# A change to a kernel

A Trainium2 kernel in Tile for eight cores. Each change is traced through the code before it is run; then its result is given, and at the end why.

## The inputs

From the reference program:

~~~python
kernel_name = 'mk_adj_resnorm_d4_adj_r2_d05767'
~~~

The reference program's inputs, by name, type and shape, before any split over the cores:

~~~text
x: bfloat16 [4096, 128]
adj: bfloat16 [4096, 4096]
L0_gnn_kernel: bfloat16 [128, 128]
L0_gnn_bias: bfloat16 [128]
L0_gnn_beta: bfloat16 [4096]
L1_gnn_W: bfloat16 [128, 256]
L1_gnn_b: bfloat16 [128]
L2_gnn_W: bfloat16 [128, 128]
L2_gnn_b: bfloat16 [128]
L2_gnn_gamma: bfloat16 [128]
L2_gnn_beta: bfloat16 [128]
L3_gnn_W_self: bfloat16 [128, 128]
L3_gnn_W_neigh: bfloat16 [128, 128]
~~~

## The kernel

This version passes the check below.

~~~python
from contextlib import ExitStack
import concourse.bass as bass
import concourse.tile as tile
from concourse import mybir
from concourse.masks import make_identity
BF = mybir.dt.bfloat16
F32 = mybir.dt.float32
ACT = mybir.ActivationFunctionType
ALU = mybir.AluOpType
AX = mybir.AxisListType
ENG = mybir.EngineType
R8 = ("core_a", "core_b", "hbm")
NQ = 4
NR = 8
EPS = 1e-5
SLOPE = 0.2
def input_shard_spec():
    return {"adj": (R8, None), "L0_gnn_beta": (R8,)}
def kernel(tc, ins, outs):
    nc = tc.nc
    with ExitStack() as st:
        st.enter_context(tc.manual_schedule(engines={ENG.PE, ENG.DVE, ENG.Activation}))
        body(nc, tc, ins, outs[0], st)
def body(nc, tc, ins, out, st):
    adj, x, beta0 = ins["adj"], ins["x"], ins["L0_gnn_beta"]
    cst = st.enter_context(tc.sbuf_pool(name="cst", bufs=1))
    big = st.enter_context(tc.sbuf_pool(name="big", bufs=1))
    wk = st.enter_context(tc.sbuf_pool(name="wk", bufs=3))
    pt = st.enter_context(tc.psum_pool(name="pt", bufs=2))
    pagg = st.enter_context(tc.psum_pool(name="pagg", bufs=1))
    py = st.enter_context(tc.psum_pool(name="py", bufs=2))
    xg = [[big.tile([128, NR, 128], BF, name=f"xg{l}_{q}") for q in range(NQ)] for l in range(1, 4)]
    xo = big.tile([128, NR, NQ, 128], BF, name="xo")
    stats_all = big.tile([128, NR, 9], F32, name="stats_all")
    adjT = [big.tile([128, NQ, 8, 128], BF, name=f"adjT{m}") for m in range(4)]
    def aT_chunk(q, k, r):
        return adjT[r // 2][:, q, (r % 2) * 4 + k, :]
    def aT_rows(k, r, p0, n):
        return adjT[r // 2][:, :, (r % 2) * 4 + k, p0:p0 + n].rearrange("j q p -> j p q")
    pieces = [(q, 0) for q in range(4)] + [(q, m) for m in (1, 2, 3) for q in range(3)] + [(3, m) for m in (1, 2, 3)]
    warm = cst.tile([128, 128], BF, name="warm")
    nc.vector.memset(warm[:], 0.0)
    eps_t = cst.tile([128, 1], F32, name="eps_t")
    nc.vector.memset(eps_t[:], EPS)
    row0 = cst.tile([128, 128], BF, name="row0")
    b1 = cst.tile([128, 128], BF, name="b1")
    for t in (row0, b1):
        nc.vector.memset(t[:], 0.0)
    nc.vector.memset(row0[0:1, :], 1.0)
    sq0 = cst.tile([128, 1], F32, name="sq0")
    nc.scalar.activation(out=sq0[:], in_=eps_t[:], func=ACT.Sqrt)
    ident = cst.tile([128, 128], BF, name="ident")
    make_identity(nc, ident[:])
    x_own = cst.tile([128, NQ, 128], BF, name="x_own")
    x_all = [big.tile([128, 2, NQ, 128], BF, name=f"x_all{m}") for m in range(4)]
    beta_c = cst.tile([128, NQ], BF, name="beta_c")
    bias_bc = cst.tile([128, 128], BF, name="bias_bc")
    gb = cst.tile([128, 3], BF, name="gb")
    adj_sb, wts = {}, {}
    adjv = adj.rearrange("(p q) j -> p q j", q=NQ)
    xv = x.rearrange("(r p q) f -> p r q f", p=128, q=NQ)
    def load(dst, src):
        nc.sync.dma_start(out=dst, in_=src)
    def load_adj(qs, ms):
        t = big.tile([128, len(qs), len(ms) * 1024], BF, name=f"adj{qs[0]}_{ms[0]}")
        src = adjv[:, qs[0]:qs[-1] + 1, ms[0] * 1024:(ms[-1] + 1) * 1024]
        parts = 2 if not adj_sb else 1
        for i in range(parts):
            cols = bass.ts(i, len(ms) * 1024 // parts)
            load(t[:, :, cols], src[:, :, cols])
        for i, q in enumerate(qs):
            for j, m in enumerate(ms):
                adj_sb[q, m] = t[:, i, bass.ts(j, 1024)]
    def load_x(m):
        load(x_all[m][:], xv[:, 2 * m:2 * m + 2])
    def load_w(nm):
        wts[nm] = cst.tile(list(ins[nm].shape), BF, name="w_" + nm)
        load(wts[nm][:], ins[nm][:, :])
    pid = nc.sync.partition_id()
    loaded = []
    for q, m in pieces:
        load_adj((q,), (m,))
        if m not in loaded and (q, m) != (0, 0):
            load_x(m)
            loaded.append(m)
        if (q, m) == (1, 1):
            load_w("L0_gnn_kernel")
        if (q, m) == (2, 2):
            load(x_own[:], x[bass.ds(pid * 512, 512), :].rearrange("(p q) f -> p q f", q=NQ))
            load(bias_bc[:], ins["L0_gnn_bias"][None, :].to_broadcast([128, 128]))
            load(beta_c[:], beta0.rearrange("(p q) -> p q", q=NQ))
    load_w("L1_gnn_W")
    load(b1[0:1, :], ins["L1_gnn_b"][None, :])
    load_w("L2_gnn_W")
    load_w("L3_gnn_W_self")
    load_w("L3_gnn_W_neigh")
    with nc.allow_non_contiguous_dma(reason="three 128-element vectors"):
        load(gb[:, 0:1], ins["L2_gnn_gamma"][:, None])
        load(gb[:, 1:2], ins["L2_gnn_beta"][:, None])
        load(gb[:, 2:3], ins["L2_gnn_b"][:, None])
    cc = st.enter_context(tc.collective(
        replica_groups=[list(range(8))],
        shared_outs=[t[:] for l in xg for t in l] + [xo[:]] + [stats_all[:]], sems=18))
    sems = cc.sems
    dcopy = lambda o, i: nc.vector.tensor_copy(out=o, in_=i)
    acopy = lambda o, i: nc.scalar.copy(out=o, in_=i)
    def transp(dst, src, eng, in_py=False):
        p = py.tile([128, 1024], BF, name="y") if in_py else pt.tile([128, 1024], BF, name="ptr")
        nc.tensor.transpose(p[:, :128], src, ident[:])
        eng(dst, p[:, :128])
    def keep_warm(n):
        p = pagg.tile([128, 128], F32, name="agg2")
        for i in range(n):
            nc.tensor.matmul(p[:], lhsT=warm[:], rhs=warm[:], start=True, stop=True)
    xa = [big.tile([128, 8, 130], BF, name=f"xa{m}") for m in range(4)]
    xa_own = cst.tile([128, NQ, 130], BF, name="xa_own")
    for t in xa + [xa_own]:
        nc.vector.memset(t[:, :, 128:129], 1.0)
    aN = [cst.tile([128, 128], BF, name=f"aN{q}")[:] for q in range(NQ)]
    sc = cst.tile([128, 2, NQ], F32, name="sc")
    scb = cst.tile([128, NQ, 2], F32, name="scb")
    deg = cst.tile([128, NQ], F32, name="deg")
    inv0 = cst.tile([128, NQ], F32, name="inv0")
    xb0 = [cst.tile([128, 128], F32, name=f"xb0_{q}")[:] for q in range(NQ)]
    dbeta = [cst.tile([128, 128], BF, name=f"dbeta{q}")[:] for q in range(NQ)]
    aT = [cst.tile([128, 128], BF, name=f"aT{q}")[:] for q in range(NQ)]
    xn = [[cst.tile([128, 128], BF, name=f"xn{l}_{q}")[:] for q in range(NQ)] for l in range(1, 4)]
    xn.append([cst.tile([128, 128], BF, name=f"xn4_{q}")[:] for q in range(NQ)])
    xT2 = cst.tile([128, 128, NQ], BF, name="xT2")
    xT = {1: [cst.tile([128, 128], BF, name=f"xT1_{q}")[:] for q in range(NQ)], 2: [xT2[:, :, q] for q in range(NQ)]}
    cen = cst.tile([128, 128], BF, name="cen")
    nm0 = cst.tile([128, NQ], F32, name="nm0")
    W0c = cst.tile([128, 128], BF, name="W0c")
    W0t = cst.tile([128, 128], BF, name="W0t")
    W1T = cst.tile([128, 2, 128], BF, name="W1T")
    W3c = [cst.tile([128, 128], BF, name=f"W3c{i}") for i in range(2)]
    def T(q, k, before=None):
        p = pt.tile([128, 1024], BF, name="ptr")
        av = adj_sb[q, k].rearrange("i (r p k) -> i r k p", p=128, k=4)
        for rr in range(2):
            for kk in range(4):
                nc.tensor.transpose(p[:, bass.ts(rr * 4 + kk, 128)], av[:, rr, kk], ident[:])
        if before:
            before()
        nc.vector.tensor_copy(out=adjT[k][:, q].rearrange("j c i -> j (c i)"), in_=p[:])
    ps = {}
    def augment(m):
        dcopy(xa[m][:, :, 0:128], x_all[m][:].rearrange("p r q f -> p (r q) f"))
    def A0(q, k):
        if k == 0:
            ps[0, q] = pagg.tile([128, 129], F32, name=f"agg{q}")
        for c in range(8):
            nc.tensor.matmul(ps[0, q][:], lhsT=aT_chunk(q, c % 4, 2 * k + c // 4), rhs=xa[k][:, c, 0:129], start=k == 0 and c == 0, stop=False)
        if k == 3:
            nc.tensor.matmul(ps[0, q][:], lhsT=dbeta[q], rhs=xa_own[:, q, 0:129], start=False, stop=True)
    def evac(l, q):
        acopy(aT[q], ps[l, q][:])
    def send(l, q):
        dst, s = xg[l - 1][q], sems[(l - 1) * 4 + q]
        cc.remote_dma_broadcast_einops(dst[:], xw2[q] if l == 2 else xn[l - 1][q], remote_sem=s, repeat="R p f -> S p R f")
        cc.wait_inc(s, 16, acquire=[dst[:]])
    t_, mv_, sd_ = {}, {}, {}
    bs_ = {}
    def ln_bs(l, q):
        bs_[l, q] = cst.tile([128, 6], F32, name=f"ln_s{l}_{q}")
        nc.vector.bn_stats(out=bs_[l, q][:], in_=t_[l, q][:])
    def ln_ba(l, q):
        mv_[l, q] = cst.tile([128, 2], F32, name=f"ln_mv{l}_{q}")
        nc.vector.bn_aggr(out=mv_[l, q][:], in_=bs_[l, q][:])
    def ln_stats(l, q):
        ln_bs(l, q)
        ln_ba(l, q)
    def ln_sd(l, q):
        sd_[l, q] = cst.tile([128, 1], F32, name=f"ln_sd{l}_{q}")
        if l == 1:
            nc.scalar.activation(out=sd_[l, q][:], in_=mv_[l, q][:, 1:2], func=ACT.Sqrt, bias=eps_t[:], scale=1.0)
        else:
            sq = wk.tile([128, 128], BF, name="ln_sq")
            ss = wk.tile([128, 1], F32, name="ln_ss")
            nc.scalar.activation(out=sq[:], in_=t_[l, q][:], func=ACT.Square, accum_out=ss[:])
            nc.scalar.activation(out=sd_[l, q][:], in_=ss[:], func=ACT.Sqrt, bias=eps_t[:], scale=1.0 / 128)
    def ln_out(l, q, eng=nc.vector):
        rs = sc[:, 0, q:q + 1] if l == 2 else cst.tile([128, 1], F32, name=f"ln_rs{l}_{q}")[:]
        nc.vector.reciprocal(out=rs, in_=sd_[l, q][:])
        if l == 1:
            eng.tensor_scalar(out=xn[l][q], in0=t_[l, q][:], scalar1=mv_[l, q][:, 0:1], scalar2=rs, op0=ALU.subtract, op1=ALU.mult)
        elif eng is nc.scalar:
            eng.mul(out=xn[l][q], in_=t_[l, q][:], mul=rs)
        else:
            eng.tensor_scalar(out=xn[l][q], in0=t_[l, q][:], scalar1=rs, scalar2=None, op0=ALU.mult)
    y_ = {}
    def new_y(l, q):
        y_[l, q] = py.tile([128, 128], F32, name="y")
        return y_[l, q]
    def new_t(l, q):
        t_[l, q] = cst.tile([128, 128], F32, name=f"t{l}_{q}")
        return t_[l, q]
    def deg_of(q):
        nc.vector.reciprocal(out=inv0[:, q:q + 1], in_=ps[0, q][:, 128:129])
    def y0(q):
        nc.tensor.matmul(new_y(0, q)[:], lhsT=aT[q], rhs=W0c[:], start=True, stop=True)
    def t0(q):
        deg_of(q)
        nc.vector.scalar_tensor_tensor(out=new_t(0, q)[:], in0=y_[0, q][:], scalar=inv0[:, q:q + 1], in1=xb0[q], op0=ALU.mult, op1=ALU.add)
    def ownT(l, q, eng=acopy):
        transp(xT[l][q], xn[l - 1][q], eng)
    def A(l, q, ks, rs=range(NR)):
        for k in ks:
            if (l, q) not in ps:
                ps[l, q] = pagg.tile([128, 128], F32, name=f"agg{q}")
                seen[l, q] = 0
            for r in rs:
                nc.tensor.matmul(ps[l, q][:], lhsT=xg[l - 1][k][:, r, :], rhs=aT_chunk(q, k, r),
                                 start=seen[l, q] == 0, stop=seen[l, q] == 31)
                seen[l, q] += 1
    seen = {}
    def own0(q):
        junk = wk.tile([128, 128], F32, name="junk")
        nc.scalar.activation(out=junk[:], in_=xb0[q], func=ACT.Copy, scale=-1.0 / 128, accum_out=nm0[:, q:q + 1])
    perm = cst.tile([128, NQ, 128], BF, name="perm")
    mask = cst.tile([128, 2, NQ], F32, name="mask")
    def make_perm():
        nc.gpsimd.tensor_copy(out=perm[:].rearrange("p b (a q) -> p (b a) q", q=NQ), in_=ident[:].unsqueeze(2).to_broadcast([128, 128, NQ]))
        for i in range(2):
            nc.vector.reduce_sum(out=mask[:, i], in_=ident[:].rearrange("p (g q) -> p q g", q=NQ), axis=AX.X)
    keep_warm(20)
    make_perm()
    first = [pieces.index((0, m)) for m in range(4)]
    def aN_of(q):
        acopy(aN[q], ps[0, q][:, 0:128])
    def aT_of(q):
        transp(aT[q], aN[q], acopy, in_py=True)
    for s in range(12):
        T(*pieces[s], (lambda: augment(first.index(s))) if s in first[1:] else None)
        if s == 0:
            augment(0)
        if s == 1:
            keep_warm(2)
        if s:
            A0(*pieces[s - 1])
        if s == 5:
            nc.vector.tensor_scalar(out=cen[:], in0=ident[:], scalar1=-1.0 / 128, scalar2=None, op0=ALU.add)
        if s == 8:
            transp(W0t[:], wts["L0_gnn_kernel"][:], acopy, in_py=True)
        if s == 9:
            p = py.tile([128, 128], F32, name="y")
            nc.tensor.matmul(p[:], lhsT=W0t[:], rhs=cen[:], start=True, stop=True)
            acopy(W0c[:], p[:])
        if s == 10:
            nc.gpsimd.tensor_copy(out=xa_own[:, :, 0:128], in_=x_own[:])
            for q in range(NQ):
                nc.gpsimd.tensor_add(out=xb0[q], in0=x_own[:, q], in1=bias_bc[:])
                own0(q)
            for q in range(NQ):
                nc.gpsimd.tensor_scalar(out=xb0[q], in0=xb0[q], scalar1=nm0[:, q:q + 1], scalar2=None, op0=ALU.add)
        if s >= 10:
            for q in (2 * s - 20, 2 * s - 19):
                nc.vector.tensor_scalar(out=dbeta[q], in0=ident[:], scalar1=beta_c[:, q:q + 1], scalar2=None, op0=ALU.mult)
    aN_of(0)
    T(2, 3)
    aT_of(0)
    A0(1, 3)
    y0(0)
    aN_of(1)
    def tail0(q):
        t0(q)
        ln_sd(0, q)
    T(3, 1, lambda: t0(0))
    aT_of(1)
    ln_sd(0, 0)
    A0(2, 3)
    y0(1)
    aN_of(2)
    def before32():
        t0(1)
        aT_of(2)
        ln_out(0, 0, nc.scalar)
        send(1, 0)
    T(3, 2, before32)
    ln_sd(0, 1)
    A0(3, 1)
    y0(2)
    def before33():
        t0(2)
        ln_out(0, 1, nc.scalar)
        send(1, 1)
    T(3, 3, before33)
    ln_sd(0, 2)
    A0(3, 2)
    A(1, 0, (0,))
    A0(3, 3)
    ln_out(0, 2, nc.scalar)
    send(1, 2)
    aN_of(3)
    A(1, 1, (0,))
    aT_of(3)
    A(1, 0, (1,), range(7))
    y0(3)
    A(1, 0, (1,), range(7, 8))
    t0(3)
    ln_sd(0, 3)
    ln_out(0, 3)
    send(1, 3)
    A(1, 1, (1,))
    A(1, 2, (0,))
    ownT(1, 0)
    W2c = cst.tile([128, 128], BF, name="W2c")
    p = py.tile([128, 128], F32, name="y")
    nc.tensor.matmul(p[:], lhsT=cen[:], rhs=wts["L2_gnn_W"][:], start=True, stop=True)
    acopy(W2c[:], p[:])
    A(1, 3, (0,))
    ownT(1, 1)
    A(1, 0, (2,))
    ownT(1, 2)
    for h in range(2):
        transp(W1T[:, h], wts["L1_gnn_W"][:, bass.ts(h, 128)], acopy, in_py=True)
    A(1, 1, (2,))
    ownT(1, 3)
    def y1(q):
        y = new_y(1, q)
        nc.tensor.matmul(y[:], lhsT=row0[:], rhs=b1[:], start=True, stop=False)
        nc.tensor.matmul(y[:], lhsT=xT[1][q], rhs=W1T[:, 0], start=False, stop=False)
        nc.tensor.matmul(y[:], lhsT=aT[q], rhs=W1T[:, 1], start=False, stop=True)
    xw2 = [cst.tile([128, 128], BF, name=f"xw2_{q}")[:] for q in range(NQ)]
    t1T = [cst.tile([128, 128], BF, name=f"t1T{q}")[:] for q in range(NQ)]
    def t1_T(q):
        transp(t1T[q], t_[1, q][:], acopy)
    def w2(q):
        nc.tensor.matmul(new_y(2, q)[:], lhsT=t1T[q], rhs=W2c[:], start=True, stop=True)
    def out1(q):
        rs = cst.tile([128, 1], F32, name=f"ln_rs1_{q}")
        nc.vector.reciprocal(out=rs[:], in_=sd_[1, q][:])
        nc.vector.tensor_scalar(out=xw2[q], in0=y_[2, q][:], scalar1=rs[:], scalar2=None, op0=ALU.mult)
        send(2, q)
        rs1[q] = rs
    rs1 = {}
    def xn2_of(q):
        nc.vector.tensor_scalar(out=xn[1][q], in0=t_[1, q][:], scalar1=mv_[1, q][:, 0:1], scalar2=rs1[q][:], op0=ALU.subtract, op1=ALU.mult)
    def t1(q):
        t_[1, q] = cst.tile([128, 128], BF, name=f"t1_{q}")
        nc.vector.scalar_tensor_tensor(out=t_[1, q][:], in0=y_[1, q][:], scalar=0.0, in1=xn[0][q], op0=ALU.max, op1=ALU.add)
    A(1, 0, (3,))
    evac(1, 0)
    A(1, 1, (3,))
    evac(1, 1)
    y1(0)
    t1(0)
    ln_stats(1, 0)
    A(1, 2, (1,))
    t1_T(0)
    ln_sd(1, 0)
    y1(1)
    t1(1)
    A(1, 2, (2,), range(6))
    w2(0)
    out1(0)
    A(1, 2, (2,), range(6, 8))
    t1_T(1)
    ln_stats(1, 1)
    xn2_of(0)
    A(1, 2, (3,))
    evac(1, 2)
    w2(1)
    ln_sd(1, 1)
    out1(1)
    A(1, 3, (1,))
    y1(2)
    t1(2)
    ln_stats(1, 2)
    xn2_of(1)
    A(1, 3, (2,))
    A(1, 3, (3,), range(5))
    t1_T(2)
    A(1, 3, (3,), range(5, 8))
    evac(1, 3)
    ln_sd(1, 2)
    A(2, 0, (0,), range(3))
    w2(2)
    out1(2)
    A(2, 0, (0,), range(3, 8))
    y1(3)
    t1(3)
    ln_stats(1, 3)
    xn2_of(2)
    A(2, 0, (1,))
    A(2, 1, (0,), range(4))
    t1_T(3)
    ln_sd(1, 3)
    A(2, 1, (0,), range(4, 8))
    A(2, 1, (1,), range(2))
    w2(3)
    out1(3)
    xn2_of(3)
    degc = cst.tile([128, NQ], F32, name="degc")
    nc.vector.reciprocal(out=deg[:], in_=inv0[:])
    nc.vector.tensor_sub(out=deg[:], in0=deg[:], in1=beta_c[:])
    nc.vector.tensor_scalar(out=degc[:], in0=deg[:], scalar1=1.0, scalar2=None, op0=ALU.max)
    nc.vector.reciprocal(out=sc[:, 1], in_=degc[:])
    ownT(2, 0)
    A(2, 1, (1,), range(2, 8))
    ownT(2, 1)
    A(2, 0, (2,))
    A(2, 1, (2,))
    ownT(2, 2)
    A(2, 2, (0, 1))
    ownT(2, 3)
    hs = wk.tile([128, 9], F32, name="hs")
    hs3 = wk.tile([128, 18], F32, name="hs3")
    hmv3 = wk.tile([128, 2], F32, name="hmv3")
    nc.vector.memset(hs[:, 0:1], 384.0)
    h_sb = cst.tile([128, 512], F32, name="h_sb")
    gam = cst.tile([128, 3], F32, name="gam")
    dcopy(gam[:, 0:1], gb[:, 0:1])
    nc.vector.tensor_scalar(out=gam[:, 1:2], in0=gb[:, 0:1], scalar1=-1.0, scalar2=None, op0=ALU.mult)
    nc.vector.tensor_mul(out=gam[:, 2:3], in0=gb[:, 0:1], in1=gb[:, 2:3])
    def h_of(q):
        nc.vector.bn_stats(out=hs[:, 3:9] if q == 3 else hs3[:, 6 * q:6 * q + 6], in_=ps[2, q][:])
        nc.scalar.activation(out=h_sb[:, bass.ts(q, 128)], in_=ps[2, q][:], func=ACT.Identity, scale=gam[:, 0:1], bias=gam[:, 2:3])
    A(2, 0, (3,))
    h_of(0)
    A(2, 1, (3,))
    h_of(1)
    A(2, 2, (2, 3))
    h_of(2)
    nc.vector.bn_aggr(out=hmv3[:], in_=hs3[:])
    dcopy(hs[:, 1:2], hmv3[:, 0:1])
    nc.vector.tensor_scalar(out=hs[:, 2:3], in0=hmv3[:, 1:2], scalar1=384.0, scalar2=None, op0=ALU.mult)
    A(2, 3, (0,))
    Wz = cst.tile([128, 128], BF, name="Wz")
    W3t = [cst.tile([128, 128], BF, name=f"W3t{i}") for i in range(2)]
    for i, nm in enumerate(("L3_gnn_W_self", "L3_gnn_W_neigh")):
        transp(W3t[i][:], wts[nm][:], acopy)
    A(2, 3, (1, 2, 3))
    h_of(3)
    cc.remote_dma_broadcast_einops(stats_all[:], hs[:], remote_sem=sems[16], repeat="R p f -> S p R f")
    cc.wait_inc(sems[16], 16, acquire=[stats_all[:]])
    keep_warm(12)
    for i in range(2):
        p = py.tile([128, 128], F32, name="y")
        nc.tensor.matmul(p[:], lhsT=W3t[i][:], rhs=cen[:], start=True, stop=True)
        acopy(W3c[i][:], p[:])
    pz = pagg.tile([128, 128], F32, name="agg1")
    nc.tensor.matmul(pz[:], lhsT=cen[:], rhs=W3c[0][:], start=True, stop=True)
    keep_warm(20)
    hmv = wk.tile([128, 2], F32, name="hmv")
    nc.vector.bn_aggr(out=hmv[:], in_=stats_all[:].rearrange("p r s -> p (r s)"))
    hmg = wk.tile([128, 1], F32, name="hmg")
    nc.vector.scalar_tensor_tensor(out=hmg[:], in0=hmv[:, 0:1], scalar=gb[:, 2:3], in1=gam[:, 1:2], op0=ALU.add, op1=ALU.mult)
    hsd = wk.tile([128, 1], F32, name="hsd")
    nc.scalar.activation(out=hsd[:], in_=hmv[:, 1:2], func=ACT.Sqrt, bias=eps_t[:], scale=1.0)
    acopy(Wz[:], pz[:])
    hrs = wk.tile([128, 1], F32, name="hrs")
    nc.vector.reciprocal(out=hrs[:], in_=hsd[:])
    hsh = wk.tile([128, 1], F32, name="hsh")
    nc.vector.scalar_tensor_tensor(out=hsh[:], in0=hmg[:], scalar=hrs[:], in1=gb[:, 1:2], op0=ALU.mult, op1=ALU.add)
    u = [cst.tile([128, 128], BF, name=f"u{q}") for q in range(NQ)]
    v = cst.tile([128, 128, NQ], BF, name="v")
    def bn_u(q):
        hq = h_sb[:, bass.ts(q, 128)]
        if q < 2:
            nc.vector.tensor_scalar(out=u[q][:], in0=hq, scalar1=hrs[:], scalar2=hsh[:], op0=ALU.mult, op1=ALU.add)
        else:
            nc.scalar.activation(out=u[q][:], in_=hq, func=ACT.Identity, bias=hsh[:], scale=hrs[:])
    def bn_v(q):
        nc.vector.scalar_tensor_tensor(out=v[:, :, q], in0=u[q][:], scalar=SLOPE, in1=u[q][:], op0=ALU.mult, op1=ALU.max)
        nc.tensor.matmul(t_[2, q], lhsT=v[:, :, q], rhs=cen[:], start=False, stop=True)
    for q in range(NQ):
        if q < 2:
            t_[2, q] = py.tile([128, 128], F32, name="y")[:]
        else:
            t_[2, q] = pt.tile([128, 1024], BF, name="ptr")[:, :256].bitcast(F32)
        nc.tensor.matmul(t_[2, q], lhsT=xT[2][q], rhs=cen[:], start=True, stop=False)
    bn_u(0)
    bn_u(2)
    bn_v(0)
    bn_u(1)
    bn_u(3)
    bn_v(1)
    bn_v(2)
    bn_v(3)
    zps = pagg.tile([128, 512], F32, name="agg3")
    for b in range(NQ):
        i = 0
        for w in (Wz, cen):
            for src in (xT2, v):
                nc.tensor.matmul(zps[:, bass.ts(b, 128)], lhsT=src[:, bass.ts(b, 32), :].rearrange("f p q -> f (p q)"), rhs=w[:], start=i == 0, stop=i == 3)
                i += 1
    keep_warm(12)
    for q in range(NQ):
        ln_sd(2, q)
        ln_out(2, q)
        send(3, q)
    z3 = [cst.tile([128, 128], F32, name=f"z3_{q}")[:] for q in range(NQ)]
    def z3_of(q):
        nc.vector.tensor_scalar(out=z3[q], in0=zps[:, bass.ts(q, 128)], scalar1=scb[:, q, 0:1], scalar2=None, op0=ALU.mult)
    def A3(b, ks, p0=0, n=32, bank=None):
        if ks[0] == 0:
            ps[3, b, p0] = pagg.tile([128, 4 * n], F32, name=bank or f"agg{b}")
        for k in ks:
            for r in range(NR):
                nc.tensor.matmul(ps[3, b, p0][:], lhsT=xg[2][k][:, r, :], rhs=aT_rows(k, r, 32 * b + p0, n),
                                 start=k == 0 and r == 0, stop=k == 3 and r == 7)
    def evac3(b):
        acopy(aT[b], ps[3, b, 0][:])
    def y3(q):
        nc.tensor.matmul(new_y(3, q)[:], lhsT=aT[q], rhs=W3c[1][:], start=True, stop=True)
    def t3(q):
        nc.vector.scalar_tensor_tensor(out=new_t(3, q)[:], in0=y_[3, q][:], scalar=scb[:, q, 1:2], in1=z3[q], op0=ALU.mult, op1=ALU.add)
    ov = out.rearrange("(r p q) f -> p r q f", p=128, q=NQ)
    def send_out(q, sem, p0=0, p1=128):
        rows = slice(32 * q + p0 // 4, 32 * q + p1 // 4)
        cc.remote_dma_broadcast_einops(xo[rows], xn[3][q][p0:p1, :], remote_sem=sem, repeat="R (a b) f -> S a R b f", sizes={"b": 4})
        cc.wait_inc(sem, 16, acquire=[xo[rows]])
    def store(p0, p1):
        nc.sync.dma_start(out=ov[p0:p1], in_=xo[p0:p1])
    A3(0, (0,))
    A3(1, (0,))
    A3(0, (1,))
    A3(1, (1,))
    schl = wk.tile([128, 2, 2, NQ], BF, name="schl")
    dcopy(schl[:, :, 0], sc[:])
    nc.vector.tensor_tensor(out=schl[:, :, 1], in0=sc[:], in1=schl[:, :, 0], op=ALU.subtract)
    sp = pagg.tile([128, NQ * 2, 2 * NQ], F32, name="agg2")
    for b in range(NQ):
        nc.tensor.matmul(sp[:, 2 * b:2 * b + 2].rearrange("p s q -> p (s q)"), lhsT=perm[:, b], rhs=schl[:].rearrange("p s h q -> p (s h q)"), start=True, stop=True)
    spm = wk.tile([128, NQ * 2, 2 * NQ], F32, name="spm")
    nc.vector.tensor_tensor(out=spm[:], in0=sp[:], in1=mask[:].rearrange("p h q -> p (h q)").unsqueeze(1).to_broadcast([128, NQ * 2, 2 * NQ]), op=ALU.mult)
    nc.vector.reduce_sum(out=scb[:].rearrange("p b s -> p (b s)"), in_=spm[:], axis=AX.X)
    for q in range(NQ):
        z3_of(q)
    A3(0, (2,))
    A3(1, (2,))
    A3(0, (3,))
    evac3(0)
    A3(1, (3,))
    evac3(1)
    y3(0)
    t3(0)
    ln_sd(3, 0)
    A3(2, (0,))
    y3(1)
    t3(1)
    ln_sd(3, 1)
    ln_out(3, 0)
    send_out(0, sems[12])
    store(0, 32)
    ln_out(3, 1)
    send_out(1, sems[13])
    store(32, 64)
    A3(2, (1, 2, 3))
    evac3(2)
    def A3h(h, ks):
        A3(3, ks, 16 * h, 16, ("agg3", "agg0")[h])
    def evac_h(h):
        (dcopy if h else acopy)(aT[3][:, bass.ts(h, 64)], ps[3, 3, 16 * h][:])
    y3h, t3h = {}, {}
    def y3_h(h):
        y3h[h] = py.tile([128, 128], F32, name="y")
        nc.tensor.matmul(y3h[h][bass.ts(h, 64), :], lhsT=aT[3][:, bass.ts(h, 64)], rhs=W3c[1][:], start=True, stop=True)
    def tail_h(h, between=None):
        rows = bass.ts(h, 64)
        t = cst.tile([128, 128], F32, name=f"t3h{h}")
        nc.vector.scalar_tensor_tensor(out=t[rows, :], in0=y3h[h][rows, :], scalar=scb[rows, 3, 1:2], in1=z3[3][rows, :], op0=ALU.mult, op1=ALU.add)
        if between:
            between()
        sq = cst.tile([128, 128], BF, name=f"sq3h{h}")
        ss = cst.tile([128, 3], F32, name=f"ss3h{h}")
        nc.scalar.activation(out=sq[rows, :], in_=t[rows, :], func=ACT.Square, accum_out=ss[rows, 0:1])
        nc.scalar.activation(out=ss[rows, 1:2], in_=ss[rows, 0:1], func=ACT.Sqrt, bias=eps_t[rows, :], scale=1.0 / 128)
        nc.vector.reciprocal(out=ss[rows, 2:3], in_=ss[rows, 1:2])
        nc.vector.tensor_scalar(out=xn[3][3][rows, :], in0=t[rows, :], scalar1=ss[rows, 2:3], scalar2=None, op0=ALU.mult)
    A3h(0, (0, 1))
    y3(2)
    t3(2)
    ln_sd(3, 2)
    ln_out(3, 2)
    send_out(2, sems[14])
    A3h(0, (2, 3))
    evac_h(0)
    A3h(1, (0, 1))
    y3_h(0)
    A3h(1, (2, 3))
    tail_h(0, lambda: evac_h(1))
    send_out(3, sems[15], 0, 64)
    store(64, 112)
    y3_h(1)
    tail_h(1)
    send_out(3, sems[17], 64, 128)
    store(112, 128)
~~~

## The check

Each version is built for the chip and then run in the instruction-level simulator with its race detector on. The run must end, and the outputs must be finite and agree with the reference within bounds. A version can fail by a data race, a semaphore race, a deadlock, NaN or inf, wrong values, a read of memory that it has not written, or a refusal by the build. The simulator fills memory that was never written with NaN and refuses most reads of bytes that still belong to an earlier tile. Tile gives a tile its slot at its first write; tiles of one tag take their slots in the order in which the code first writes them, while other ready work may be reordered; a deadlock over slots is found when the kernel is built.

## Change 1, to the kernel above

~~~diff
--- before.py
+++ after.py
@@ -85,7 +85,7 @@
             loaded.append(m)
         if (q, m) == (1, 1):
             load_w("L0_gnn_kernel")
-        if (q, m) == (2, 2):
+        if (q, m) == (1, 3):
             load(x_own[:], x[bass.ds(pid * 512, 512), :].rearrange("(p q) f -> p q f", q=NQ))
             load(bias_bc[:], ins["L0_gnn_bias"][None, :].to_broadcast([128, 128]))
             load(beta_c[:], beta0.rearrange("(p q) -> p q", q=NQ))
@@ -231,6 +231,9 @@
     def aT_of(q):
         transp(aT[q], aN[q], acopy, in_py=True)
     for s in range(12):
+        if s == 11:
+            for q in range(NQ):
+                nc.vector.tensor_scalar(out=dbeta[q], in0=ident[:], scalar1=beta_c[:, q:q + 1], scalar2=None, op0=ALU.mult)
         T(*pieces[s], (lambda: augment(first.index(s))) if s in first[1:] else None)
         if s == 0:
             augment(0)
@@ -248,14 +251,12 @@
             acopy(W0c[:], p[:])
         if s == 10:
             nc.gpsimd.tensor_copy(out=xa_own[:, :, 0:128], in_=x_own[:])
-            for q in range(NQ):
-                nc.gpsimd.tensor_add(out=xb0[q], in0=x_own[:, q], in1=bias_bc[:])
-                own0(q)
-            for q in range(NQ):
-                nc.gpsimd.tensor_scalar(out=xb0[q], in0=xb0[q], scalar1=nm0[:, q:q + 1], scalar2=None, op0=ALU.add)
-        if s >= 10:
-            for q in (2 * s - 20, 2 * s - 19):
-                nc.vector.tensor_scalar(out=dbeta[q], in0=ident[:], scalar1=beta_c[:, q:q + 1], scalar2=None, op0=ALU.mult)
+            for i in range(NQ + 2):
+                if i < NQ:
+                    nc.gpsimd.tensor_add(out=xb0[i], in0=x_own[:, i], in1=bias_bc[:])
+                    own0(i)
+                if i >= 2:
+                    nc.gpsimd.tensor_scalar(out=xb0[i - 2], in0=xb0[i - 2], scalar1=nm0[:, i - 2:i - 1], scalar2=None, op0=ALU.add)
     aN_of(0)
     T(2, 3)
     aT_of(0)
@@ -274,7 +275,7 @@
     def before32():
         t0(1)
         aT_of(2)
-        ln_out(0, 0, nc.scalar)
+        ln_out(0, 0)
         send(1, 0)
     T(3, 2, before32)
     ln_sd(0, 1)
@@ -287,8 +288,8 @@
     T(3, 3, before33)
     ln_sd(0, 2)
     A0(3, 2)
+    A0(3, 3)
     A(1, 0, (0,))
-    A0(3, 3)
     ln_out(0, 2, nc.scalar)
     send(1, 2)
     aN_of(3)
~~~

### Trace

1. Hunks in order.
 - Loads: `x_own`, `bias_bc` and `beta_c` are now issued at piece (1, 3), not (2, 2). Sync queue and three `cst` tiles.
 - Loop head: at `s == 11`, all four `dbeta[q]` are written by the Vector engine before `T`.
 - `s == 10`: `xb0` add, `own0` and `xb0` mean subtraction become one staggered loop of six trips over `xb0`, `nm0`, `junk`. The old `s >= 10` dbeta block goes.
 - `before32`: `ln_out(0, 0)` moves from `nc.scalar` to the default Vector engine. Touches `ln_rs0_0` and `xn[0][0]`.
 - `A0(3, 3)` goes ahead of `A(1, 0, (0,))`. Banks `agg3` and `agg0`.

2. Load position. `pieces` by index: 0-3 are (0..3, 0); 4-6 are (0..2, 1); 7-9 are (0..2, 2); 10, 11, 12 are (0,3), (1,3), (2,3); 13-15 are (3,1), (3,2), (3,3). The three loads go from after index 9 to after index 11. Each condition is true exactly once, so nothing is loaded twice or missed. `load_x(3)` comes at index 10 and is not affected. `pid` is obtained before the loop.

3. Can the later load make a cycle? At s = 10, Pool reads `x_own` while the load stands behind piece 11's adjacency load. Those loads write bufs=1 tiles with distinct names (`adj1_3` and so on), with no earlier user of the slot. No load in the `pieces` loop waits on compute, so the sync queue advances through them whatever PE, Scalar and Vector do. The cost is time only.

4. `dbeta`: who writes before the first read? The reader is `lhsT=dbeta[q]` in `A0(q, k)` when `k == 3`. First such call is `A0(*pieces[s - 1])` with s = 11, that is `A0(0, 3)`. The new loop sits at the top of trip 11, before `T(1, 3)` and that call. q runs 0, 1, 2, 3 with `beta_c[:, q:q + 1]`, so four tiles are filled. Next readers are `A0(1, 3)`, `A0(2, 3)` and `A0(3, 3)`, all later. The old block wrote 0, 1 at s = 10 and 2, 3 at s = 11, the same set. Operands are an SBUF bf16 input, a [128,1] bf16 scalar and an SBUF output, which VectorE takes.

5. Could these four hold up Vector in a way that blocks PE and returns? They wait on `beta_c`, from sync, and `ident`. Behind them is the evacuation of T(1, 3). PE fills that `ptr` slot after T(0, 3)'s and T(2, 2)'s copies, which stand ahead on Vector. T(0, 3)'s copy follows `augment(3)`, which needs only `x_all[3]`. No wait returns to Vector itself.

6. The staggered loop by hand. i = 0: add xb0[0], own0(0). i = 1: add xb0[1], own0(1). i = 2: add xb0[2], own0(2), then subtract on xb0[0] with `nm0[:, 0:1]`. i = 3: add xb0[3], own0(3), subtract on xb0[1] with `nm0[:, 1:2]`. i = 4: subtract on xb0[2] with 2:3. i = 5: subtract on xb0[3] with 3:4. Every tile gets one add, one mean and one subtraction, in that order, with matching indices.

7. Is there a write of `xb0[i-2]` while Scalar still reads it in `own0`? It is a cross-engine WAR on a tile, and the column of `nm0` is a RAW; Tile tracks both and emits the semaphores. Suppose `nm0` were tracked as a whole tile: own0(3) would then wait on the subtraction of xb0[0], which waits on own0(2). Scalar's order is own0(0..3), so own0(2) is already ahead. In the traced order Pool's add 3 comes after subtract 0, and own0(3) needs add 3. The chain goes forward only. `junk` has three slots and four writers; own0(3) reuses the slot of own0(0), on the same engine and earlier.

8. Pool touches `xb0`, `x_own`, `bias_bc` and `nm0`, all SBUF. The Trainium skill warns that consecutive Pool instructions do not order different Q7 cores, but each core here reads only its own 16 partitions, with start partition 0 for every operand. That hazard does not arise. `xb0` is first read by Vector in `t0(0)`, inside T(3, 1), after every subtraction in program order.

9. `ln_out(0, 0)` on Vector. It takes the last branch: `tensor_scalar(out=xn[0][0], in0=t_[0, 0], scalar1=rs, scalar2=None, op0=ALU.mult)`. The value is the same product as the Scalar `mul`. `rs` was already made by Vector's `reciprocal`; the read-after-write on one engine is the case where the Trainium skill says a DRAIN does not suffice, and Tile inserts the wait from the tracked dependency. `sd_[0, 0]` comes from `ln_sd(0, 0)`, traced before `A0(2, 3)`.

10. Vector order there: t0(0), copy of T(3,1), t0(1), reciprocal, multiply, copy of T(3,2). Scalar: copy of aT[1], ln_sd(0,0), aN_of(2), copy of aT[2]. ln_sd(0,0) needs t0(0), already ahead on Vector. t0(1) needs y0(1), which needs aT[1], copied ahead of ln_sd(0,0). The `y` slots alternate aT_of(0), y0(0), aT_of(1), y0(1), aT_of(2), y0(2); y0(1) reuses y0(0)'s slot, released by t0(0). aT_of(2) reuses aT_of(1)'s. None of this waits on the new multiply. Its reader, `send(1, 0)`, is still directly after it and depends on `xn[0][0]` whichever engine wrote it.

11. `A0(3, 3)` earlier on PE. It needs `adjT[3][:, 3]`, evacuated at the end of T(3, 3) on Vector, behind t0(2), which needs y0(2), ahead on PE. It needs `xa[3]` and `dbeta[3]`, both written. It continues the group in `agg3` opened by `A0(3, 0)` with `start` only at k = 0, c = 0; order is now 0, 1, 2, 3 as before, with stop on the dbeta matmul.

12. Does moving `A(1, 0, (0,))` later harm its bank? It opens `agg0` with a start of its own, after the old `agg0` was read by aN_of(0) and deg_of(0). Different bank tag, so no `has_written` bits of `agg3` are cleared. Its `xg[0][0]` still has `wait_inc` with acquire, traced earlier in `send(1, 0)`. Nothing needed to complete that send on any core lies behind PE's A(1, 0); PE now does more local work before it blocks. `ps[1, 0]` and `seen` start at that call, and together with it the `range(7)` and later slices still sum to 32.

13. Weighing. No new tile, semaphore or pool tag is added, and space is unchanged. The riskiest new access is the overlap of Pool's subtraction on `xb0[i - 2]` with Scalar's `own0` passes; it is closed by the `i >= 2` index, which makes the reader of each tile precede its writer in program order, under Tile's tracking. The forecast is that the version passes.

Verdict before the run: it passes the check (chance of passing: 94 in 100).

### Result

The version passed the check.

## Why change 1 passed

A near version read memory that it had not written, or went out of bounds:

~~~text
concourse.bass_interp.WorkerFailure: Worker process crashed during simulation: 1 (exit code 1), 2 (exit code 1), 3 (exit code 1), 4 (exit code 1), 5 (exit code 1), 6 (exit code 1), 7 (exit code 1), 8 (exit code 1)
Worker 1 raised RuntimeError: Attempt to read data for sbuf tensor dbeta0_237 (id: 76) accessed memory that's uninitialized
(The other workers' errors are in this exception's `raised`, and on stderr.)
~~~

From that version to this one:

~~~diff
--- before.py
+++ after.py
@@ -232,4 +232,7 @@
         transp(aT[q], aN[q], acopy, in_py=True)
     for s in range(12):
+        if s == 11:
+            for q in range(NQ):
+                nc.vector.tensor_scalar(out=dbeta[q], in0=ident[:], scalar1=beta_c[:, q:q + 1], scalar2=None, op0=ALU.mult)
         T(*pieces[s], (lambda: augment(first.index(s))) if s in first[1:] else None)
         if s == 0:
@@ -255,7 +258,4 @@
                 if i >= 2:
                     nc.gpsimd.tensor_scalar(out=xb0[i - 2], in0=xb0[i - 2], scalar1=nm0[:, i - 2:i - 1], scalar2=None, op0=ALU.add)
-        if s == 11:
-            for q in range(NQ):
-                nc.vector.tensor_scalar(out=dbeta[q], in0=ident[:], scalar1=beta_c[:, q:q + 1], scalar2=None, op0=ALU.mult)
     aN_of(0)
     T(2, 3)
~~~

The place where this could most easily have broken is the position of the `dbeta` writes. `A0(q, k)` reads `lhsT=dbeta[q]` only when `k == 3`. `pieces[10]` is (0, 3), so the first such read is `A0(*pieces[s - 1])` in trip `s == 11`. The passing version writes all four tiles under `if s == 11:` at the top of that trip, before `T` and before `A0`.

The near version held the same three lines at the end of the trip. There `A0(0, 3)` was traced first and read `dbeta[0]` before any instruction had written it. The message names `dbeta0_237` as uninitialized SBUF, which is that tile.

The original kernel was protected by `if s >= 10:`, whose trip 10 wrote `dbeta[0]` and `dbeta[1]` ahead of that read; trip 11 wrote 2 and 3, first read by `A0(2, 3)` and `A0(3, 3)` after the loop.

The deciding rule comes from the code and the message: in unrolled code like this, Tile by itself gives a read no dependency on a write that the code places later, and the simulator refuses a plain (not transposing) matmul's read of `lhsT` bytes never written.

On a chip. No chip run of this version is shown, and a pass in the simulator leaves that open.

The trace in hindsight. Step 4 decided it: the first `k == 3` call is `A0(0, 3)` at `s = 11`, and the new loop precedes it.

Step 5 is false in "after T(0, 3)'s and T(2, 2)'s copies". With two `ptr` slots, T(1, 3) reuses only T(2, 2)'s slot; T(0, 3) holds the other. Its conclusion, that no wait returns to Vector, stands.

Step 13 ranked the `xb0` overlap as the riskiest access. The near run points to the `dbeta` order, which step 4 had closed. The pass settles for the checker the doubts over the staggered `xb0` loop, the later load and the earlier `A0(3, 3)`.

To carry over. When writes that a loop made over several trips are gathered into one, find the first trip that reads each tile and check that the gathered writes stand before that read within the trip, not merely in the same trip.
